# A change to a kernel

A Trainium2 kernel in Tile. Each change is traced through the code before it is run; then its result is given, and at the end why.

## The inputs

From the reference program:

~~~python
kernel_name = 'mk_sandwich_d2_jaxref_r4_fe0d1c'
~~~

The reference program's inputs, by name, type and shape:

~~~text
L0_attn_X: float32 [8, 512, 256]
L0_attn_Wq: float32 [512, 256]
L0_attn_Wk: float32 [512, 256]
L0_attn_Wv: float32 [512, 256]
L0_attn_Wo: float32 [256, 512]
L0_attn_lq1: float32 [16, 16]
L0_attn_lk1: float32 [16, 16]
L0_attn_lq2: float32 [16, 16]
L0_attn_lk2: float32 [16, 16]
L0_attn_rms_scale: float32 [32]
L0_ffn_wqkv: float32 [2, 256, 1536]
L0_ffn_q_scale: float32 [2, 64]
L0_ffn_k_scale: float32 [2, 64]
L0_ffn_wo: float32 [2, 512, 256]
L0_ffn_ln_g: float32 [2, 256]
L0_ffn_ln_b: float32 [2, 256]
L0_ffn_w1: float32 [2, 256, 1364]
L0_ffn_b1: float32 [2, 1364]
L0_ffn_w2: float32 [2, 682, 256]
L0_ffn_b2: float32 [2, 256]
L1_attn_Wqk_t: float32 [256, 256]
L1_attn_Wv_t: float32 [256, 256]
L1_attn_Wo_t: float32 [256, 256]
L1_attn_tau_t: float32 [16, 1, 1]
L1_attn_Wqk_c: float32 [256, 256]
L1_attn_Wv_c: float32 [256, 256]
L1_attn_Wo_c: float32 [256, 256]
L1_attn_tau_c: float32 [8, 1, 1]
L1_attn_ln1_w: float32 [256]
L1_attn_ln1_b: float32 [256]
L1_attn_ln2_w: float32 [256]
L1_attn_ln2_b: float32 [256]
L1_attn_gamma1: float32 [256]
L1_attn_gamma2: float32 [256]
L1_ffn_gate_w: float32 [256, 8]
L1_ffn_w1: float32 [8, 256, 512]
L1_ffn_b1: float32 [8, 512]
L1_ffn_ln1_g: float32 [8, 512]
L1_ffn_ln1_b: float32 [8, 512]
L1_ffn_w2: float32 [8, 512, 256]
L1_ffn_b2: float32 [8, 256]
L1_ffn_ln_g: float32 [256]
L1_ffn_ln_b: float32 [256]
~~~

## The kernel

This version passes the check below. Parts that the changes do not touch are left out, as marked.

~~~python
from contextlib import ExitStack
import numpy as np
import concourse.bass as bass
import concourse.tile as tile
from concourse import mybir
from concourse._compat import with_exitstack
F32 = mybir.dt.float32
BF16 = mybir.dt.bfloat16
AF = mybir.ActivationFunctionType
ALU = mybir.AluOpType
AX = mybir.AxisListType
PSUM = bass.MemoryType.PSUM
P = 128
NB = 8
NT = 4
S = P * NT
D = 256
DC = D // P
EPS = 1e-5
NEG = -3.0e38
AH = 16
FH = 8
FL = 2
HID = int(D * 4 * 2 / 3)
HCH = [(m, min(P, HID - m)) for m in range(0, HID, P)]
TH = 16
CH = 8
NE = 8
EH = 2 * D
EC = EH // P
PARTS = 2
CAP = NB // PARTS * S
TILES = 2 * CAP // P + NE
ROWS = NE * CAP + NE * P
C_WIDTHS = dict(ID=P, G=P, MASK=5 * P, BLK=P, ONE=P, TIE=NE * NE, K16=1, SA=1, SB=1, EPS=1, K0=1, H0=1, H1=1, B32=P, TRI=P,
                CAP=NE, STEP=CAP // P, TILE=TILES)
C_N = sum(C_WIDTHS.values())
(C_ID, C_G, C_MASK, C_BLK, C_ONE, C_TIE, C_K16, C_SA, C_SB, C_EPS, C_K0, C_H0, C_H1, C_B32, C_TRI,
 C_CAP, C_STEP, C_TILE) = np.cumsum([0] + list(C_WIDTHS.values())[:-1]).tolist()
def constants():
# ... lines 41 to 43 left out
    same = (p[:, None] // 32) == (p[None, :] // 32)
# ... lines 45 to 70 left out
    sc = base[None, :] ** power[:, None]
    cos, sin = np.cos(ang), np.sin(ang)
    r = np.stack([
        np.concatenate([cos * sc, cos * sc], -1) * f(8.0),
        np.concatenate([cos / sc, cos / sc], -1),
        np.concatenate([-sin * sc, sin * sc], -1) * f(8.0),
        np.concatenate([-sin / sc, sin / sc], -1),
    ]).astype(np.float32)
    r = np.ascontiguousarray(r.reshape(4, NT, P, 64).transpose(2, 0, 1, 3)).reshape(P, 4 * NT * 64)
    return c, r
class Between:
    def __init__(self):
        self.work = []
    def add(self, parts):
        self.work.append(parts)
    def __call__(self):
        if self.work and next(self.work[0], self) is self:
            self.work.pop(0)
    def end(self):
        while self.work:
            self()
class Net:
    def __init__(self, tc, a, out):
        self.tc, self.nc, self.a, self.out = tc, tc.nc, a, out
        self.flip = 0
    def begin(self, ctx):
        nc = self.nc
        keep = ctx.enter_context(self.tc.tile_pool(name="keep", bufs=1))
        self.const = keep.tile([P, C_N], F32, name="const", tag="const")
        nc.sync.dma_start(self.const, self.a["const"])
        self.ident = self.const[:, C_ID:C_ID + P]
        self.mhalf = keep.tile([P, 64], F32, name="mhalf", tag="mhalf")
        nc.gpsimd.memset(self.mhalf, -0.5)
        self.x = keep.tile([P, NB * NT, D], F32, name="x", tag="x")
        xin = self.a["L0_attn_X"].rearrange("b (t p) d -> p b t d", p=P)
        for b in range(NB):
            nc.sync.dma_start(self.x[:, b * NT:(b + 1) * NT, :], xin[:, b])
    def xb(self, b):
        return self.x[:, b * NT:(b + 1) * NT, :]
    def copy(self, out, in_):
        self.flip ^= 1
        if self.flip:
            self.nc.scalar.copy(out, in_)
        else:
            self.nc.vector.tensor_copy(out, in_)
    def power(self, out, in_, mul, add):
        nc = self.nc
        nc.gpsimd.tensor_scalar(out, in_, mul, add, ALU.mult, ALU.add)
        nc.gpsimd.tensor_tensor(out, out, self.mhalf[:, :out.shape[1]], ALU.pow)
    def norm(self, pool, srcs, outs):
        nc, n = self.nc, len(srcs)
        mv = pool.tile([P, n, 2], F32, name="mv", tag=f"mv{n}", bufs=3)
        st = pool.tile([P, n, 6], F32, name="st", tag=f"st{n}", bufs=3)
        for i, s in enumerate(srcs):
            nc.vector.bn_stats(st[:, i, :], s)
        for i in range(n):
            nc.vector.bn_aggr(mv[:, i, :], st[:, i, :])
        rs = pool.tile([P, n], F32, name="rs", tag=f"rs{n}", bufs=3)
        self.power(rs, mv[:, :, 1], 1.0, EPS)
        for i, (s, o) in enumerate(zip(srcs, outs)):
            nc.vector.tensor_scalar(o, s, mv[:, i, 0:1], rs[:, i:i + 1], ALU.subtract, ALU.mult)
    def norm_rows(self, pool, src, out):
        self.norm(pool, [src[:, t, :] for t in range(NT)], [out[:, t, :] for t in range(NT)])
    def turned(self, ps, src, dst, scale=None, bias=None):
        nc = self.nc
        for c in range(src.shape[2] // P):
            pt = ps.tile([P, S], F32, name="pt", tag="ps")
            for t in range(NT):
                nc.tensor.transpose(pt[:, t * P:(t + 1) * P], src[:, t, c * P:(c + 1) * P], self.ident)
            if scale is None:
                self.copy(dst[:, c, :], pt)
            else:
                nc.scalar.activation(dst[:, c, :], pt, AF.Identity, bias=bias[:, c:c + 1], scale=scale[:, c:c + 1])
    def mm(self, out, pairs):
        for i, (l, r) in enumerate(pairs):
            self.nc.tensor.matmul(out, lhsT=l, rhs=r, start=i == 0, stop=i == len(pairs) - 1)
    def project(self, ps, lhs, rhs, use, first=range(0, NT, 2)):
        for t0 in first:
            pp = ps.tile([P, 2, D], F32, name="pp", tag="ps")
            for t in range(2):
                self.mm(pp[:, t, :], list(zip(lhs(t0 + t), rhs)))
            use(t0, pp)
    def column(self, pool, src, n, tag):
        t = pool.tile([P, n], F32, name=tag, tag=tag)
        self.nc.sync.dma_start(t, src.rearrange("(c p) -> p c", p=P))
        return t
    def row(self, pool, src, n, tag):
        t = pool.tile([P, n], F32, name=tag, tag=tag)
        self.nc.sync.dma_start(t, src.partition_broadcast(P))
        return t
    def tok(self, t):
        return slice(t * P, (t + 1) * P)
    def load_diff(self, ctx):
        nc, a = self.nc, self.a
        w = ctx.enter_context(self.tc.tile_pool(name="wdiff", bufs=1))
        self.wq = w.tile([P, DC, 512], F32, name="wq", tag="wq")
        self.wk = w.tile([P, DC, 512], F32, name="wk", tag="wk")
        self.wv = w.tile([P, DC, 512], F32, name="wv", tag="wv")
        self.wo = w.tile([P, 4, D], F32, name="wo", tag="wo")
        for t, n in ((self.wv, "wvT"), (self.wq, "wqT"), (self.wk, "wkT"), (self.wo, "woT")):
            nc.sync.dma_start(t, a[n].rearrange("(c p) f -> p c f", p=P))
        rms = w.tile([P, 1], F32, name="rms", tag="rms")
# ... lines 173 to 177 left out
        for i in "12":
            q = w.tile([P, AH, 16], F32, name="lq" + i, tag="lq" + i)
            k = w.tile([P, AH, 16], F32, name="lk" + i, tag="lk" + i)
# ... lines 181 to 183 left out
            s = w.tile([P, AH], F32, name="ls" + i, tag="ls" + i)
# ... lines 185 to 187 left out
        nlam = w.tile([P, AH], F32, name="nlam", tag="nlam")
        nc.vector.tensor_sub(nlam, lam[1], lam[0])
        nc.vector.tensor_scalar_add(nlam, nlam, -0.8)
        self.nlam = w.tile([P, 4], F32, name="nlam4", tag="nlam4")
# ... lines 192 to 195 left out
    def spreads(self, pool):
        s = []
        for i in range(2):
            t = pool.tile([P, NT, 4, 32], F32, name=f"spread{i}", tag=f"spread{i}")
            self.nc.gpsimd.memset(t, 0.0)
            s.append(t)
        return s
    def maxima(self, ps, sp):
        pm = ps.tile([P, S], F32, name="pm", tag="ps")
        for t in range(NT):
            self.nc.tensor.transpose(pm[:, self.tok(t)], sp[:, t].rearrange("p g e -> p (g e)"), self.ident)
        return pm
    def diff(self, nb):
        with ExitStack() as ctx:
            pool = lambda n, b, **k: ctx.enter_context(self.tc.tile_pool(name=n, bufs=b, **k))
            wk, small = pool("d_wk", 2), pool("d_small", 4)
            big, ps = pool("d_big", 3, space=PSUM), pool("d_ps", 2, space=PSUM)
            nc = self.nc
            seqs, qk, es, pos, got, outs = {}, {}, {}, {}, {}, {}
            group = lambda g: slice(32 * g, 32 * g + 32)
            ones = self.const[:, C_ONE:C_ONE + 32]
            own = self.const[:, C_MASK:C_MASK + P].unsqueeze(1).to_broadcast([P, 2, P])
            column = lambda c: self.const[:, c:c + 1]
            def prepare(b):
                h = wk.tile([P, NT, D], F32, name="h", tag="h", bufs=1)
                self.norm_rows(small, self.xb(b), h)
                yield
                hT = wk.tile([P, DC, S], F32, name="hT", tag="hT")
                self.turned(ps, h, hT)
                v = wk.tile([P, NT, AH, 32], F32, name="v", tag="v")
                seqs[b] = hT, v
                yield
                for t in range(NT):
                    pv = ps.tile([P, AH, 32], F32, name="pv", tag="ps")
                    self.mm(pv.rearrange("p h e -> p (h e)"),
                            [(hT[:, c, self.tok(t)], self.wv[:, c, :]) for c in range(DC)])
                    nc.scalar.copy(v[:, t], pv)
                    yield
            def queries(n):
                b, r = divmod(n // 2, 4)
                hT = seqs[b][0]
                pq = ps.tile([P, S], F32, name="pq", tag="ps")
                self.mm(pq, [(self.wq[:, c, self.tok(r)], hT[:, c, :]) for c in range(DC)])
                for i, c in enumerate((C_H0, C_H1)):
                    q = wk.tile([P, S], F32, name=f"qT{i}", tag=f"qT{i}")
                    nc.scalar.activation(q, pq, AF.Copy, scale=column(c))
                    qk[n + i] = [q]
            def keys(n):
                b, r = divmod(n // 2, 4)
                hT = seqs[b][0]
                pk = ps.tile([P, S], F32, name="pk", tag="ps")
                self.mm(pk, [(self.wk[:, c, self.tok(r)], hT[:, c, :]) for c in range(DC)])
                for i, (c, one) in enumerate(((C_H0, C_K16), (C_H1, C_K0))):
                    k = wk.tile([P, S], F32, name=f"kT{i}", tag=f"kT{i}")
                    nc.scalar.activation(k, pk, AF.Identity, bias=column(one), scale=column(c))
                    qk[n + i].append(k)
            def slot(m, e):
                if m is not None:
                    n, t, g0 = m
                    qT, kT = qk[n]
                    w = (t + 1) * P
                    sc = big.tile([P, 2, S], F32, name="sc", tag="big")
                    for i in range(2):
                        g = group(g0 + i)
                        nc.tensor.matmul(sc[:, i, :w], lhsT=qT[g, self.tok(t)], rhs=kT[g, :w], start=True, stop=True)
                if e is not None:
                    n, k, h0 = e
                    qT, kT = qk[n]
                    if (n, k) not in es:
                        es[n, k] = wk.tile([P, 4, S - k * P], F32, name=f"e{k}", tag=f"e{k}")
                    x = es[n, k]
                    sa = big.tile([P, 2, S], F32, name="sa", tag="big")
                    for i in range(2):
                        g = group(h0 + i)
                        nc.tensor.matmul(sa[:, i, :S - k * P], lhsT=kT[g, self.tok(k)], rhs=qT[g, k * P:], start=True, stop=True)
                if m is not None:
                    n, t, g0 = m
                    nc.vector.tensor_add(sc[:, :, w - P:w], sc[:, :, w - P:w], own)
                    nc.vector.tensor_reduce(self.spread[n % 2][:, t, g0:g0 + 2, 0 if n % 2 else 16], sc[:, :, :w], AX.X, ALU.max, negate=True)
                if e is not None:
                    n, k, h0 = e
                    nc.scalar.activation(x[:, h0:h0 + 2, :], sa[:, :, :S - k * P], AF.Exp, scale=0.25)
                    if h0 == 0:
                        nc.gpsimd.affine_select(x[:, :, :P], x[:, :, :P], [[0, 4], [1, P]], ALU.is_ge, 0.0, base=0, channel_multiplier=-1)
            def lower(n):
                qT = qk[n][0]
                nc.vector.tensor_add(qT, qT, self.maxima(ps, self.spread[n % 2]))
            def values(n, k):
                b, r = divmod(n // 2, 4)
                if k == 0:
                    pos[n] = ps.tile([P, S], F32, name="po", tag="ps")
                x = es[n, k]
                for g in range(4):
                    nc.tensor.matmul(pos[n][group(g), k * P:], lhsT=seqs[b][1][:, k, 4 * r + g, :], rhs=x[:, g, :],
                                     start=k == 0, stop=k == NT - 1)
                if k:
                    y = es[n, 0][:, :, k * P:]
                    nc.gpsimd.tensor_add(y, y, es.pop((n, k)))
                if k == NT - 1:
                    got[n] = wk.tile([P, S], F32, name=f"oc{n % 2}", tag=f"oc{n % 2}")
                    if n % 2:
                        nc.scalar.activation(got[n], pos.pop(n), AF.Copy, scale=self.nlam[:, r:r + 1])
                    else:
                        nc.scalar.copy(got[n], pos.pop(n))
            def divide(n):
                b, r = divmod(n // 2, 4)
                x = es.pop((n, 0))
                pn = ps.tile([P, S], F32, name="pn", tag="ps")
                for g in range(4):
                    nc.tensor.matmul(pn[group(g), :], lhsT=ones, rhs=x[:, g, :], start=True, stop=True)
                rec = wk.tile([P, S], F32, name="rec", tag="rec")
                nc.scalar.activation(rec, pn, AF.Ln)
                nc.scalar.activation(rec, rec, AF.Exp, scale=-1.0)
                nc.vector.tensor_mul(got[n], got[n], rec)
                if n % 2:
                    between.add(heads(n // 2))
            def heads(m):
                b, r = divmod(m, 4)
                if r == 0:
                    outs[b] = wk.tile([P, 4, S], F32, name="oT", tag="oT", bufs=1)
                oc = got.pop(2 * m)
                nc.vector.tensor_add(oc, oc, got.pop(2 * m + 1))
                sq = wk.tile([P, S], F32, name="sq", tag="sq", bufs=1)
                nc.gpsimd.tensor_mul(sq, oc, oc)
                yield
                pr = ps.tile([P, S], F32, name="pr", tag="ps")
                self.mm(pr, [(self.const[:, C_B32:C_B32 + P], sq)])
                rs = wk.tile([P, S], F32, name="rs", tag="sq", bufs=1)
                nc.scalar.activation(rs, pr, AF.Ln, bias=column(C_EPS))
                nc.scalar.activation(rs, rs, AF.Exp, scale=-0.5)
                nc.gpsimd.tensor_mul(outs[b][:, r, :], oc, rs)
                if r == 3:
                    between.add(finish(b))
            def finish(b):
                oT = outs.pop(b)
                def add(t0, pp):
                    z = wk.tile([P, 2, D], F32, name="z", tag="z")
                    self.norm(small, [pp[:, t, :] for t in range(2)], [z[:, t, :] for t in range(2)])
                    xs = self.xb(b)[:, t0:t0 + 2, :]
                    nc.gpsimd.tensor_add(xs, xs, z)
                for t0 in range(0, NT, 2):
                    self.project(ps, lambda t: [oT[:, c, self.tok(t)] for c in range(4)], [self.wo[:, c, :] for c in range(4)], add, [t0])
                    yield
            between = Between()
            nc.scalar.preload_act_table_set("natural_log_exp_and_others")
            total = 8 * nb
            between.add(prepare(0))
            between.end()
            queries(0)
            keys(0)
            rows = (0, 3, 2, 1)
            def unit(s, o, tiles):
                n, j = divmod(s, 8)
                return (n, tiles[j // 2], o ^ 2 * (j % 2)) if 0 <= n < total else None
            for s in range(8 * (total + 2)):
                n, j = divmod(s, 8)
                slot(unit(s, 0, rows), unit(s - 10, 2, range(NT)))
                if j < 4 and 0 <= n - 2 < total:
                    values(n - 2, j)
                if j == 0 and 0 <= n - 1 < total:
                    lower(n - 1)
                if n % 8 == 2 and j == 4 and n // 8 + 1 < nb:
                    between.add(prepare(n // 8 + 1))
                if n % 2 and n + 1 < total:
                    if j == 4:
# ... lines 361 to 363 left out
                if j == 5 and 0 <= n - 2 < total:
                    divide(n - 2)
                if j in (1, 3, 7) or j in (4, 6) and n % 2 == 0:
                    between()
                qk.pop(n - 2, None) if j == 7 else None
            between.end()
    def load_projections(self, w, l):
        nc, a = self.nc, self.a
        g = {}
        g["qkv"] = w.tile([P, DC, 1536], F32, name=f"qkv{l}", tag="qkv")
        nc.sync.dma_start(g["qkv"], a["L0_ffn_wqkv"][l].rearrange("(c p) f -> p c f", p=P))
        g["rot"] = w.tile([P, 4, NT, 64], F32, name=f"rot{l}", tag="rot")
        nc.sync.dma_start(g["rot"].rearrange("p k t e -> p (k t e)"), a["rotary"])
        for k, n in ((0, "L0_ffn_q_scale"), (1, "L0_ffn_k_scale")):
            s = w.tile([P, 2, 64], F32, name=f"s{l}{k}", tag=f"s{k}")
            nc.sync.dma_start(s[:, 0, :], a[n][l].partition_broadcast(P))
            for i in range(2):
                nc.sync.dma_start(s[:, 1, 32 * i:32 * i + 32], a[n][l][32 - 32 * i:64 - 32 * i].partition_broadcast(P))
            for i in range(2):
                t = g["rot"][:, 2 * i + k]
                nc.gpsimd.tensor_mul(t, t, s[:, i, :].unsqueeze(1).to_broadcast([P, NT, 64]))
        return g
    def load_local(self, w, l):
        nc, a = self.nc, self.a
        g = {}
        g["wo"] = w.tile([P, 4, D], F32, name=f"lwo{l}", tag="wo")
        nc.sync.dma_start(g["wo"], a["L0_ffn_wo"][l].rearrange("(c p) f -> p c f", p=P))
        g["w1"] = w.tile([P, DC, 2 * HID], F32, name=f"lw1{l}", tag="w1")
        nc.sync.dma_start(g["w1"], a["L0_ffn_w1"][l].rearrange("(c p) f -> p c f", p=P))
        n, full = len(HCH), HID // P
        g["w2"] = w.tile([P, n, D], F32, name=f"lw2{l}", tag="w2")
        nc.sync.dma_start(g["w2"][:, :full, :], a["L0_ffn_w2"][l][:full * P].rearrange("(c p) f -> p c f", p=P))
        nc.sync.dma_start(g["w2"][:HID - full * P, full, :], a["L0_ffn_w2"][l][full * P:])
        g["b1"] = w.tile([P, 2, n], F32, name=f"lb1{l}", tag="b1")
# ... lines 398 to 407 left out
    def local(self, nb, early, first):
        with ExitStack() as ctx:
            pool = lambda n, b, **k: ctx.enter_context(self.tc.tile_pool(name=n, bufs=b, **k))
# ... lines 411 to 415 left out
            saved = [dram.tile([P, NT, D], F32, name=f"saved{b}", tag=f"saved{b}") for b in range(nb)]
            combos = [(l, b) for l in range(FL) for b in range(nb)]
            qkv, weights, sums, attended = {}, {}, {}, {}
            two = lambda name: big.tile([P, 2, S], F32, name=name, tag="big")
            def begin(b):
                nc.sync.dma_start(saved[b], self.xb(b))
                self.norm_rows(small, self.xb(b), self.xb(b))
            def flipped(src, dsts, scale=None, bias=None):
                pt = two("lpt")
                for c in range(DC):
                    for t in range(NT):
                        nc.tensor.transpose(pt[:, c, self.tok(t)], src[:, t, self.tok(c)], self.ident)
                for c, dst in enumerate(dsts):
                    if scale is None:
                        self.copy(dst, pt[:, c, :])
                    else:
                        nc.scalar.activation(dst, pt[:, c, :], AF.Identity, bias=bias[:, c:c + 1], scale=scale[:, c:c + 1])
            def rotated(c):
# ... lines 434 to 437 left out
                hT = wk.tile([P, DC, S + 1], F32, name="lhT", tag="hT")
                nc.gpsimd.memset(hT[:, 1, 0:1], 0.0)
                flipped(y, (hT[:, 0, 0:S], hT[:, 1, 1:S + 1]))
                qT = wk.tile([P, 4, S], F32, name="lqT", tag="qT")
                kT = wk.tile([P, 4, S], F32, name="lkT", tag="kT")
                v = wk.tile([P, NT, 512], F32, name="lv", tag="lv")
                qkv[c] = qT, kT, v
                rows = {}
                def heads(t):
                    pp = two("lqk")
                    for i in range(2):
                        self.mm(pp[:, i, :], [(hT[:, c, self.tok(t)], g["qkv"][:, c, i * 512:(i + 1) * 512]) for c in range(DC)])
                    pp = pp.rearrange("p i (h e) -> p i h e", e=64)
                    sq = wk.tile([P, 2, FH, 64], F32, name="lsq", tag="lsq")
                    nc.scalar.activation(sq, pp, AF.Square)
                    ss = small.tile([P, 2, FH], F32, name="ss", tag="ss")
                    nc.vector.tensor_reduce(ss, sq, AX.X, ALU.add)
                    sf = ss.rearrange("p i h -> p (i h)")
                    nc.vector.tensor_scalar_max(sf, sf, 1e-24)
                    nc.gpsimd.tensor_tensor(sf, sf, self.mhalf[:, :2 * FH], ALU.pow)
                    cos, sin = (g["rot"][:, 2 * k:2 * k + 2, t, :].unsqueeze(2) for k in range(2))
                    over = wk.tile([P, 2, FH, 64], F32, name="over", tag="lsq")
                    for lo, hi in ((0, 32), (32, 0)):
                        nc.vector.tensor_mul(over[:, :, :, lo:lo + 32], pp[:, :, :, hi:hi + 32],
                                             sin[:, :, :, lo:lo + 32].to_broadcast([P, 2, FH, 32]))
                    qk = wk.tile([P, 2, FH, 64], F32, name="qk", tag="qk")
                    nc.vector.tensor_mul(qk, pp, cos.to_broadcast([P, 2, FH, 64]))
                    nc.gpsimd.tensor_add(qk, qk, over)
                    nc.gpsimd.tensor_mul(qk, qk, ss.unsqueeze(3).to_broadcast([P, 2, FH, 64]))
                    rows[t] = qk
                def turn(t):
                    pt = two("lpt")
                    x = rows.pop(t).rearrange("p i h e -> p (i h e)")
                    for i in range(8):
                        nc.tensor.transpose(pt[:, i // 4, self.tok(i % 4)], x[:, self.tok(i)], self.ident)
                    for i, dst in enumerate((qT, kT)):
                        self.copy(dst[:, :, self.tok(t)], pt[:, i, :].rearrange("p (c q) -> p c q", q=P))
                def values(t0):
                    pv = two("lpv")
                    for i in range(2):
                        self.mm(pv[:, i, :], [(hT[:, c, self.tok(t0 + i)], g["qkv"][:, c, 1024:]) for c in range(DC)])
                    nc.scalar.copy(v[:, t0:t0 + 2, :], pv)
# ... lines 480 to 483 left out
            def scores(c, u):
# ... lines 485 to 493 left out
                p = wk.tile([P, 2, S], F32, name="lp", tag="lp")
                c1 = C_MASK + (P if j else 0)
                nc.vector.tensor_add(p[:, :, :n], sc[:, :, :n], self.const[:, c1:c1 + n].unsqueeze(1).to_broadcast([P, 2, n]))
                nm = small.tile([P, 2, 2], F32, name="lnm", tag="lnm")
# ... lines 498 to 502 left out
                rs = small.tile([P, 2, 2], F32, name="lrs", tag="lrs")
# ... lines 504 to 516 left out
            def turned(c, u):
                p = weights.pop((c, u))
                h, j = divmod(u, 2)
                if j == 0:
                    sums[c, h] = wk.tile([P, 2, 896], F32, name="lpT", tag="lpT")
                n = 384 if j == 0 else 512
                pt = two("lpt")
                for i in range(2):
                    for k in range(n // P):
                        nc.tensor.transpose(pt[:, i, self.tok(k)], p[:, i, self.tok(k)], self.ident)
                self.copy(sums[c, h][:, :, 384 * j:384 * j + n], pt[:, :, :n])
            def attend(c, h):
                v = qkv[c][2]
                if h == 0:
                    attended[c] = wk.tile([P, 4, S], F32, name="loT", tag="loT", bufs=1)
                pT = sums.pop((c, h))
                po = two("lpo")
                for t in range(NT):
                    for k in range(max(t - 1, 0), t + 1):
                        for i in range(2):
                            nc.tensor.matmul(po[64 * i:64 * i + 64, 0, self.tok(t)], lhsT=v[:, k, (2 * h + i) * 64:(2 * h + i) * 64 + 64],
                                             rhs=pT[:, i, self.tok(t + k)], start=k == max(t - 1, 0), stop=k == t)
                nc.scalar.copy(attended[c][:, h, :], po[:, 0, :])
            def gated(c):
# ... lines 541 to 549 left out
                hs = wk.tile([P, NT, D], F32, name="hs", tag="hs", bufs=1)
# ... lines 551 to 557 left out
                hT = wk.tile([P, DC, S + 1], F32, name="ghT", tag="hT")
                flipped(hs, (hT[:, 0, 0:S], hT[:, 1, 0:S]), g["g"], g["b"])
                u = wk.tile([P, len(HCH), S], F32, name="u", tag="u", bufs=1)
                yield
                for m, (m0, n) in enumerate(HCH):
# ... lines 563 to 565 left out
                    gl = wk.tile([P, S], F32, name="gl", tag="gl")
# ... lines 567 to 577 left out
                if l == FL - 1:
                    xs = wk.tile([P, NT, D], F32, name="lx", tag="hs", bufs=1)
# ... lines 580 to 613 left out
    def load_diffusion(self, ctx):
        nc, a = self.nc, self.a
        w = ctx.enter_context(self.tc.tile_pool(name="wdiffusion", bufs=1))
        g = self.dw = {}
        for k, n, f in (("qk", "wqktT", 512), ("v", "L1_attn_Wv_t", D), ("o", "L1_attn_Wo_t", D), ("cqk", "L1_attn_Wqk_c", D),
                        ("cv", "wvcT", D), ("co", "L1_attn_Wo_c", D)):
            g[k] = w.tile([P, DC, f], F32, name="dw" + k, tag="dw" + k)
# ... lines 621 to 624 left out
        with nc.allow_non_contiguous_dma(reason="scales"):
# ... lines 626 to 628 left out
            tau = w.tile([P, 4], F32, name="tau", tag="tau")
# ... lines 630 to 632 left out
            g["ct"] = w.tile([P, DC], F32, name="ctau", tag="ctau")
# ... lines 634 to 637 left out
        for k, c in (("sa", C_SA), ("sb", C_SB)):
            g[k] = w.tile([P, 4], F32, name="d" + k, tag="d" + k)
# ... lines 640 to 642 left out
        for i in range(2):
            t = w.tile([P, NT, TH, 32], F32, name=f"tv{i}", tag=f"tv{i}")
# ... lines 645 to 647 left out
    def diffusion(self, nb):
        with ExitStack() as ctx:
            pool = lambda n, b, **k: ctx.enter_context(self.tc.tile_pool(name=n, bufs=b, **k))
# ... lines 651 to 655 left out
            def prepare(b):
                y = wk.tile([P, NT, D], F32, name="ty", tag="ty", bufs=3)
                self.norm_rows(small, self.xb(b), y)
                h = wk.tile([P, NT, D], F32, name="th", tag="th", bufs=1)
                self.norm_rows(small, y, h)
                yield
                hT = wk.tile([P, DC, S], F32, name="thT", tag="thT")
                self.turned(ps, h, hT, g["g1"], g["b1"])
                state[b] = y, hT
                yield
                for t0 in range(0, NT, 2):
                    self.project(ps, lambda t: [hT[:, c, self.tok(t)] for c in range(DC)], [g["v"][:, c, :] for c in range(DC)],
                                 lambda t0, pp: nc.scalar.copy(self.tv[b % 2][:, t0:t0 + 2, :, 0:16],
                                                               pp.rearrange("p t (h e) -> p t h e", e=16)), [t0])
                    yield
            def queries(n):
                b, r = divmod(n, 4)
                hT = state[b][1]
                pp = ps.tile([P, S], F32, name="tqk", tag="ps")
                self.mm(pp, [(g["qk"][:, c, self.tok(r)], hT[:, c, :]) for c in range(DC)])
                kT = wk.tile([P, S], F32, name="tkT", tag="tkT", bufs=3)
                nc.scalar.activation(kT, pp, AF.Identity, bias=self.const[:, C_K16:C_K16 + 1])
                sq = wk.tile([P, S], F32, name="tsq", tag="tsq", bufs=1)
                nc.gpsimd.tensor_mul(sq, kT, kT)
                qT = wk.tile([P, S], F32, name="tqT", tag="tqT", bufs=3)
                nc.gpsimd.tensor_scalar(qT, kT, g["sa"][:, r:r + 1], g["sb"][:, r:r + 1], ALU.mult, ALU.add)
                qk[n] = qT, kT, sq
            def squares(n):
                qT, kT, sq = qk[n]
                pq = ps.tile([P, S], F32, name="tq2", tag="ps")
                self.mm(pq, [(self.const[:, C_G:C_G + P], sq)])
                nc.vector.tensor_add(kT, kT, pq)
            def lower(n):
                qT = qk[n][0]
                nc.vector.tensor_add(qT, qT, self.maxima(ps, self.spread[n % 2]))
            def slot(m, e):
                if m is not None:
                    n, t, g0 = m
                    qT, kT, _ = qk[n]
                    sc = big.tile([P, 2, S], F32, name="tsc", tag="big")
                    for i in range(2):
                        q = group(g0 + i)
                        nc.tensor.matmul(sc[:, i, :], lhsT=qT[q, self.tok(t)], rhs=kT[q, :], start=True, stop=True)
                if e is not None:
                    n, k, h0 = e
                    qT, kT, _ = qk[n]
                    if (n, k) not in es:
                        es[n, k] = wk.tile([P, 4, S], F32, name="te", tag="te", bufs=4)
                    sa = big.tile([P, 2, S], F32, name="tsa", tag="big")
                    for i in range(2):
                        q = group(h0 + i)
                        nc.tensor.matmul(sa[:, i, :], lhsT=kT[q, self.tok(k)], rhs=qT[q, :], start=True, stop=True)
                if m is not None:
                    n, t, g0 = m
                    nc.vector.tensor_reduce(self.spread[n % 2][:, t, g0:g0 + 2, 16], sc, AX.X, ALU.max, negate=True)
                if e is not None:
                    n, k, h0 = e
                    nc.scalar.activation(es[n, k][:, h0:h0 + 2, :], sa, AF.Exp)
            def sums(n, k):
                b, r = divmod(n, 4)
                if k == 0:
                    pos[n] = ps.tile([P, S], F32, name="tpo", tag="ps")
                e = es.pop((n, k))
                for i in range(4):
                    nc.tensor.matmul(pos[n][group(i), :], lhsT=self.tv[b % 2][:, k, 4 * r + i, :], rhs=e[:, i, :],
                                     start=k == 0, stop=k == NT - 1)
                if k == NT - 1:
                    oc = wk.tile([P, S], F32, name="toc", tag="toc")
                    nc.scalar.copy(oc, pos.pop(n))
                    outs[n] = oc
            def divide(n):
                b, r = divmod(n, 4)
                if r == 0:
                    outs["o", b] = wk.tile([P, NT, TH, 16], F32, name="to", tag="to")
                oc = outs.pop(n)
                pt = ps.tile([P, NT, 4, 32], F32, name="tpt", tag="ps")
                for t in range(NT):
                    nc.tensor.transpose(pt[:, t].rearrange("p h e -> p (h e)"), oc[:, self.tok(t)], self.ident)
                rec = small.tile([P, NT, 4], F32, name="trec", tag="trec")
                nc.vector.reciprocal(rec, pt[:, :, :, 16])
                nc.vector.tensor_mul(outs["o", b][:, :, 4 * r:4 * r + 4, :], pt[:, :, :, 0:16],
                                     rec.unsqueeze(3).to_broadcast([P, NT, 4, 16]))
            def finish(b):
                y = state.pop(b)[0]
                o = outs.pop(("o", b))
                oT = wk.tile([P, DC, S], F32, name="toT", tag="toT", bufs=1)
                self.turned(ps, o.rearrange("p t h e -> p t (h e)"), oT)
                yield
                def add(t0, pp):
                    nc.vector.tensor_add(y[:, t0:t0 + 2, :], y[:, t0:t0 + 2, :], pp)
                for t0 in range(0, NT, 2):
                    self.project(ps, lambda t: [oT[:, c, self.tok(t)] for c in range(DC)], [g["o"][:, c, :] for c in range(DC)], add, [t0])
                    yield
                h = wk.tile([P, NT, D], F32, name="th", tag="th", bufs=1)
                self.norm_rows(small, y, h)
                yield
                hT = wk.tile([P, DC, S], F32, name="chT", tag="chT", bufs=1)
                self.turned(ps, h, hT, g["g2"], g["b2"])
                yield
                qk = wk.tile([P, NT, D], F32, name="cqk", tag="cqk", bufs=1)
# ... lines 756 to 759 left out
                pd = ps.tile([P, DC, P], F32, name="cpd", tag="ps")
                for i in range(DC):
                    self.mm(pd[:, i, :], [(qk[:, t, self.tok(i)], qk[:, t, self.tok(i)]) for t in range(NT)])
                dot = small.tile([P, DC, P], F32, name="dot", tag="dot", bufs=1)
                nc.vector.tensor_copy(dot, pd)
                dg = small.tile([P, DC, P], F32, name="dg", tag="dg", bufs=1)
                nc.gpsimd.tensor_mul(dg, dot, self.ident.unsqueeze(1).to_broadcast([P, DC, P]))
                yield
                pr = ps.tile([P, DC, P], F32, name="cpr", tag="ps")
# ... lines 769 to 773 left out
                nm = small.tile([P, DC], F32, name="cnm", tag="cnm")
                nc.vector.tensor_reduce(nm, dot, AX.X, ALU.max, negate=True)
                rs = small.tile([P, DC], F32, name="crs", tag="crs")
# ... lines 777 to 781 left out
                pw = ps.tile([P, DC, D], F32, name="cpw", tag="ps")
                for i in range(DC):
                    self.mm(pw[:, i, :], [(dot[:, i, :], g["co"][:, i, :])])
                wc = wk.tile([P, DC, D], F32, name="wc", tag="wc", bufs=1)
                self.copy(wc, pw)
                yield
                pv = ps.tile([P, DC, D], F32, name="cpv", tag="ps")
                for i in range(DC):
                    self.mm(pv[:, i, :], [(g["cv"][:, c, self.tok(i)], wc[:, c, :]) for c in range(DC)])
                wv = wk.tile([P, DC, D], F32, name="wvc", tag="wvc", bufs=1)
# ... lines 792 to 826 left out
    def scratch(self, ctx):
        nc = self.nc
        dram = ctx.enter_context(self.tc.tile_pool(name="rows", bufs=1, space=bass.MemoryType.DRAM))
        self.rows = [[dram.tile([ROWS, D], F32, name=f"{n}rows{i}", tag=f"{n}rows{i}") for n in "xy"] for i in range(PARTS)]
    def clear_rows(self, ctx):
        nc = self.nc
        w = ctx.enter_context(self.tc.tile_pool(name="zero", bufs=1))
        z = w.tile([P, 4 * D], F32, name="zero", tag="zero")
        nc.gpsimd.memset(z, 0.0)
        for x in sum(self.rows, []):
            for r in range(0, ROWS, 4 * P):
                nc.sync.dma_start(x[r:r + 4 * P].rearrange("(p r) d -> p (r d)", r=4), z)
    def load_experts(self, ctx):
        nc, a = self.nc, self.a
        w = ctx.enter_context(self.tc.tile_pool(name="wexp", bufs=1))
        g = self.ew = {}
        g["gate"] = w.tile([P, DC, NE], F32, name="gate", tag="gate")
        nc.sync.dma_start(g["gate"], a["L1_ffn_gate_w"].rearrange("(c p) f -> p c f", p=P))
        g["w1"] = w.tile([P, NE, DC, EH], F32, name="ew1", tag="ew1")
        g["w2"] = w.tile([P, NE, EC, D], F32, name="ew2", tag="ew2")
        g["b"] = w.tile([P, NE, EH + D], F32, name="ebias", tag="ebias")
        g["n"] = w.tile([P, NE, 2, EC], F32, name="enorm", tag="enorm")
# ... lines 849 to 859 left out
    def experts(self, nb):
        with ExitStack() as ctx:
            pool = lambda n, b, **k: ctx.enter_context(self.tc.tile_pool(name=n, bufs=b, **k))
# ... lines 863 to 873 left out
            def row(c, n):
                return self.const[:, c:c + n]
            def gate(b):
                part = b // per
                xf = wk.tile([P, NT, D], F32, name="xf", tag="xf", bufs=NB)
                self.norm_rows(small, self.xb(b), xf)
                yield
                xT = wk.tile([P, DC, S], F32, name="xT", tag="xz")
                self.turned(ps, xf, xT)
                yield
                pg = ps.tile([P, NT, NE], F32, name="pg", tag="ps")
                for t in range(NT):
                    self.mm(pg[:, t, :], [(xT[:, c, self.tok(t)], g["gate"][:, c, :]) for c in range(DC)])
                nm = small.tile([P, NT], F32, name="enm", tag="enm")
                nc.vector.tensor_reduce(nm, pg, AX.X, ALU.max, negate=True)
                p = small.tile([P, NT, NE], F32, name="ep", tag="ep")
# ... lines 890 to 893 left out
                ahead = small.tile([P, NT, NE, NE], F32, name="ahead", tag="ahead", bufs=1)
                same = small.tile([P, NT, NE, NE], F32, name="same", tag="same", bufs=1)
# ... lines 896 to 899 left out
                rank = small.tile([P, NT, NE], F32, name="rank", tag="rank")
                nc.vector.tensor_reduce(rank, ahead, AX.X, ALU.add)
                yield
                sel = small.tile([P, NT, NE], F32, name="sel", tag="sel")
                nc.vector.tensor_scalar(sel, rank, 1.5, None, ALU.is_lt)
                run = small.tile([P, NT + 1, NE], F32, name="run", tag="run")
# ... lines 906 to 912 left out
                pp = ps.tile([P, NT, NE], F32, name="ppos", tag="ps")
                flat = lambda x: x.rearrange("p t e -> p (t e)")
                self.mm(flat(pp), [(row(C_TRI, P), flat(sel)), (row(C_ONE, P), flat(run[:, 0:NT, :]))])
                pos = small.tile([P, NT, NE], F32, name="pos", tag="pos")
                nc.vector.tensor_add(pos, pp, row(C_CAP, NE).unsqueeze(1).to_broadcast([P, NT, NE]))
                two = small.tile([P, 2, 2, NT, NE], F32, name="two", tag="two", bufs=2)
# ... lines 919 to 921 left out
                val = small.tile([P, 2, 2, NT], F32, name="val", tag="val", bufs=NB)
                nc.vector.tensor_reduce(val, two, AX.X, ALU.add)
                slots = small.tile([P, 2 * NT], mybir.dt.int32, name="slots", tag="slots", bufs=NB)
                nc.vector.tensor_copy(slots, val[:, 0].rearrange("p k t -> p (k t)"))
                den = small.tile([P, NT], F32, name="den", tag="den")
# ... lines 927 to 941 left out
            def table(part, run):
                pc = ps.tile([P, NE], F32, name="pcount", tag="ps")
                self.mm(pc, [(row(C_ONE, P), run[:, NT, :])])
                n = small.tile([P, NE], F32, name="count", tag="count", bufs=1)
                nc.vector.tensor_copy(n, pc)
                thr = row(C_STEP, CAP // P)
                over = small.tile([P, NE, CAP // P], F32, name="over", tag="eover", bufs=1)
                nc.vector.tensor_tensor(over, n.unsqueeze(2).to_broadcast([P, NE, CAP // P]),
                                        thr.unsqueeze(1).to_broadcast([P, NE, CAP // P]), ALU.is_gt)
                nt = small.tile([P, NE], F32, name="ntiles", tag="ntiles", bufs=1)
                nc.vector.tensor_reduce(nt, over, AX.X, ALU.add)
                m = small.tile([P, NE, NE], F32, name="upto", tag="upto", bufs=1)
                nc.vector.tensor_mul(m, tie, nt.unsqueeze(1).to_broadcast([P, NE, NE]))
                end = small.tile([P, NE], F32, name="end", tag="end", bufs=1)
                nc.vector.tensor_reduce(end, m, AX.X, ALU.add)
                nc.vector.tensor_add(end, end, nt)
                ge = small.tile([P, 2, TILES, NE], F32, name="past", tag="past", bufs=1)
# ... lines 959 to 962 left out
                es = small.tile([P, 2, TILES], F32, name="estart", tag="estart", bufs=1)
                nc.vector.tensor_reduce(es, ge, AX.X, ALU.add)
                f = small.tile([P, 4, TILES], F32, name="offsets", tag="offsets", bufs=1)
# ... lines 966 to 970 left out
                tables[part] = small.tile([P, 4, TILES], mybir.dt.int32, name="table", tag="table", bufs=2)
                nc.vector.tensor_copy(tables[part], f)
            def value(part, i, k, engine, top):
                return nc.values_load(tables[part][0:1, k, i:i + 1], engines=[engine], min_val=0, max_val=top,
                                      skip_runtime_bounds_check_because="the table's expert and row are bounded as they are made")
            def load(part, i):
                x = wk.tile([P, D], F32, name="ex", tag="ex", bufs=4)
                r = value(part, i, 0, mybir.EngineType.SP, ROWS - P)
                nc.sync.dma_start(x, self.rows[part][0][bass.ds(r, P), :])
                return x, r
            def hidden(part, i, x):
                pt = pst.tile([P, DC, P], F32, name="ext", tag="pst")
                for c in range(DC):
                    nc.tensor.transpose(pt[:, c, :], x[:, self.tok(c)], self.ident)
                xT = wk.tile([P, DC, P], F32, name="exT", tag="exT")
# ... lines 986 to 988 left out
                ph = psh.tile([P, EH], F32, name="ph", tag="psh")
                self.mm(ph, [(xT[:, c, :], w1[:, bass.ds(e + c * EH, EH)]) for c in range(DC)])
                h = wk.tile([P, EH], F32, name="eh", tag="eh", bufs=3)
# ... lines 992 to 994 left out
            def outer(part, i, r, h, e, eb):
                pt = pst.tile([P, EC, P], F32, name="eht", tag="pst")
# ... lines 997 to 999 left out
                hT = wk.tile([P, EC, P], F32, name="ehT", tag="ehT")
# ... lines 1001 to 1003 left out
                py = psy.tile([P, D], F32, name="py", tag="psy")
                self.mm(py, [(hT[:, c, :], w2[:, bass.ds(e + c * D, D)]) for c in range(EC)])
                y = wk.tile([P, D], F32, name="ey", tag="ey", bufs=3)
# ... lines 1007 to 1010 left out
            def finish(b):
                xf, slots, w = routes.pop(b)
                y = self.rows[b // per][1]
                got = []
                for k in range(2):
                    t2 = wk.tile([P, NT, D], F32, name="egot", tag="egot", bufs=2)
                    for t in range(NT):
                        nc.gpsimd.indirect_dma_start(t2[:, t, :], None, y[:, :],
                                                     bass.IndirectOffsetOnAxis(ap=slots[:, k * NT + t:k * NT + t + 1], axis=0))
                    got.append(t2)
                    yield
                for k in range(2):
                    for t in range(NT):
                        nc.vector.scalar_tensor_tensor(xf[:, t, :], got[k][:, t, :], w[:, k, t:t + 1], xf[:, t, :], ALU.mult, ALU.add)
                yield
                z = wk.tile([P, NT, D], F32, name="ez", tag="xz")
                self.norm_rows(small, xf, z)
                nc.gpsimd.tensor_mul(z, z, g["lg"].unsqueeze(1).to_broadcast([P, NT, D]))
                nc.gpsimd.tensor_add(z, z, g["lb"].unsqueeze(1).to_broadcast([P, NT, D]))
                yield
                self.norm_rows(small, z, z)
                nc.gpsimd.tensor_add(z, z, self.xb(b))
                nc.sync.dma_start(xout[:, b], z)
# ... lines 1034 to 1059 left out
def network(ctx: ExitStack, tc: tile.TileContext, a, out, nb=NB, parts=(1, 2, 3, 4)):
# ... lines 1061 to 1064 left out
    with ExitStack() as local:
        early = local.enter_context(tc.tile_pool(name="early", bufs=1))
# ... lines 1067 to 1091 left out
    def groups(w):
        n = w.shape[1] // 16
        p = np.zeros((w.shape[0], n, 32), w.dtype)
        p[:, :, :16] = w.reshape(w.shape[0], n, 16)
        return p.reshape(w.shape[0], n * 32)
# ... lines 1097 to 1105 left out
def kernel(**inputs):
# ... lines 1107 to 1110 left out
    for name, v in arrange(inputs).items():
        arrays[f"in_{name}_dram"] = v
        args[name] = nc.dram_tensor(f"in_{name}_dram", v.shape, mybir.dt.from_np(v.dtype), kind="ExternalInput").ap()
    out = nc.dram_tensor("out_0_dram", (NB, S, D), F32, kind="ExternalOutput").ap()
# ... lines 1115 to 1119 left out
~~~

## The check

Each version is built for the chip and then run in the instruction-level simulator with its race detector on. The run must end, and the outputs must be finite and agree with the reference within bounds. A version can fail by a data race, a semaphore race, a deadlock, NaN or inf, wrong values, a read of memory that it has not written, or a refusal by the build. The simulator fills memory that was never written with NaN and refuses most reads of bytes that still belong to an earlier tile. Tile gives a tile its slot at its first write; tiles of one tag take their slots in the order in which the code first writes them, while other ready work may be reordered; a deadlock over slots is found when the kernel is built.

## Change 1, to the kernel above

~~~diff
--- before.py
+++ after.py
@@ -81,8 +81,8 @@
 class Between:
     def __init__(self):
         self.work = []
-    def add(self, parts):
-        self.work.append(parts)
+    def add(self, parts, first=False):
+        self.work.insert(0 if first else len(self.work), parts)
     def __call__(self):
         if self.work and next(self.work[0], self) is self:
             self.work.pop(0)
@@ -209,28 +209,28 @@
         with ExitStack() as ctx:
             pool = lambda n, b, **k: ctx.enter_context(self.tc.tile_pool(name=n, bufs=b, **k))
             wk, small = pool("d_wk", 2), pool("d_small", 4)
-            big, ps = pool("d_big", 3, space=PSUM), pool("d_ps", 2, space=PSUM)
+            psm, pse, ps = (pool(n, b, space=PSUM) for n, b in (("d_psm", 2), ("d_pse", 1), ("d_ps", 2)))
             nc = self.nc
             seqs, qk, es, pos, got, outs = {}, {}, {}, {}, {}, {}
             group = lambda g: slice(32 * g, 32 * g + 32)
             ones = self.const[:, C_ONE:C_ONE + 32]
             own = self.const[:, C_MASK:C_MASK + P].unsqueeze(1).to_broadcast([P, 2, P])
             column = lambda c: self.const[:, c:c + 1]
-            def prepare(b):
+            def rows(b):
                 h = wk.tile([P, NT, D], F32, name="h", tag="h", bufs=1)
                 self.norm_rows(small, self.xb(b), h)
-                yield
+                between.add(prepare(b, h))
+            def prepare(b, h):
                 hT = wk.tile([P, DC, S], F32, name="hT", tag="hT")
                 self.turned(ps, h, hT)
                 v = wk.tile([P, NT, AH, 32], F32, name="v", tag="v")
                 seqs[b] = hT, v
-                yield
                 for t in range(NT):
+                    yield
                     pv = ps.tile([P, AH, 32], F32, name="pv", tag="ps")
                     self.mm(pv.rearrange("p h e -> p (h e)"),
                             [(hT[:, c, self.tok(t)], self.wv[:, c, :]) for c in range(DC)])
                     nc.scalar.copy(v[:, t], pv)
-                    yield
             def queries(n):
                 b, r = divmod(n // 2, 4)
                 hT = seqs[b][0]
@@ -254,7 +254,7 @@
                     n, t, g0 = m
                     qT, kT = qk[n]
                     w = (t + 1) * P
-                    sc = big.tile([P, 2, S], F32, name="sc", tag="big")
+                    sc = psm.tile([P, 2, S], F32, name="sc", tag="sc")
                     for i in range(2):
                         g = group(g0 + i)
                         nc.tensor.matmul(sc[:, i, :w], lhsT=qT[g, self.tok(t)], rhs=kT[g, :w], start=True, stop=True)
@@ -264,7 +264,7 @@
                     if (n, k) not in es:
                         es[n, k] = wk.tile([P, 4, S - k * P], F32, name=f"e{k}", tag=f"e{k}")
                     x = es[n, k]
-                    sa = big.tile([P, 2, S], F32, name="sa", tag="big")
+                    sa = pse.tile([P, 2, S], F32, name="sa", tag="sa")
                     for i in range(2):
                         g = group(h0 + i)
                         nc.tensor.matmul(sa[:, i, :S - k * P], lhsT=kT[g, self.tok(k)], rhs=qT[g, k * P:], start=True, stop=True)
@@ -287,11 +287,11 @@
                 x = es[n, k]
                 for g in range(4):
                     nc.tensor.matmul(pos[n][group(g), k * P:], lhsT=seqs[b][1][:, k, 4 * r + g, :], rhs=x[:, g, :],
-                                     start=k == 0, stop=k == NT - 1)
+                                     start=k == 0, stop=k == 2)
                 if k:
                     y = es[n, 0][:, :, k * P:]
                     nc.gpsimd.tensor_add(y, y, es.pop((n, k)))
-                if k == NT - 1:
+                if k == 2:
                     got[n] = wk.tile([P, S], F32, name=f"oc{n % 2}", tag=f"oc{n % 2}")
                     if n % 2:
                         nc.scalar.activation(got[n], pos.pop(n), AF.Copy, scale=self.nlam[:, r:r + 1])
@@ -308,16 +308,15 @@
                 nc.scalar.activation(rec, rec, AF.Exp, scale=-1.0)
                 nc.vector.tensor_mul(got[n], got[n], rec)
                 if n % 2:
-                    between.add(heads(n // 2))
-            def heads(m):
+                    oc = got.pop(n - 1)
+                    nc.vector.tensor_add(oc, oc, got.pop(n))
+                    sq = wk.tile([P, S], F32, name="sq", tag="sq", bufs=1)
+                    nc.gpsimd.tensor_mul(sq, oc, oc)
+                    between.add(heads(n // 2, oc, sq), first=True)
+            def heads(m, oc, sq):
                 b, r = divmod(m, 4)
                 if r == 0:
                     outs[b] = wk.tile([P, 4, S], F32, name="oT", tag="oT", bufs=1)
-                oc = got.pop(2 * m)
-                nc.vector.tensor_add(oc, oc, got.pop(2 * m + 1))
-                sq = wk.tile([P, S], F32, name="sq", tag="sq", bufs=1)
-                nc.gpsimd.tensor_mul(sq, oc, oc)
-                yield
                 pr = ps.tile([P, S], F32, name="pr", tag="ps")
                 self.mm(pr, [(self.const[:, C_B32:C_B32 + P], sq)])
                 rs = wk.tile([P, S], F32, name="rs", tag="sq", bufs=1)
@@ -326,46 +325,54 @@
                 nc.gpsimd.tensor_mul(outs[b][:, r, :], oc, rs)
                 if r == 3:
                     between.add(finish(b))
+                return
+                yield
             def finish(b):
                 oT = outs.pop(b)
-                def add(t0, pp):
+                for t0 in range(0, NT, 2):
+                    pp = ps.tile([P, 2, D], F32, name="pp", tag="ps")
+                    for t in range(2):
+                        if t0 + t:
+                            yield
+                        self.mm(pp[:, t, :], [(oT[:, c, self.tok(t0 + t)], self.wo[:, c, :]) for c in range(4)])
                     z = wk.tile([P, 2, D], F32, name="z", tag="z")
                     self.norm(small, [pp[:, t, :] for t in range(2)], [z[:, t, :] for t in range(2)])
                     xs = self.xb(b)[:, t0:t0 + 2, :]
                     nc.gpsimd.tensor_add(xs, xs, z)
-                for t0 in range(0, NT, 2):
-                    self.project(ps, lambda t: [oT[:, c, self.tok(t)] for c in range(4)], [self.wo[:, c, :] for c in range(4)], add, [t0])
-                    yield
             between = Between()
             nc.scalar.preload_act_table_set("natural_log_exp_and_others")
             total = 8 * nb
-            between.add(prepare(0))
+            rows(0)
             between.end()
             queries(0)
             keys(0)
-            rows = (0, 3, 2, 1)
+            tiles = (0, 3, 2, 1)
             def unit(s, o, tiles):
                 n, j = divmod(s, 8)
                 return (n, tiles[j // 2], o ^ 2 * (j % 2)) if 0 <= n < total else None
-            for s in range(8 * (total + 2)):
+            order = ((2, (0,)), (3, (1, 3)), (4, (2,)))
+            for s in range(8 * (total + 3)):
                 n, j = divmod(s, 8)
-                slot(unit(s, 0, rows), unit(s - 10, 2, range(NT)))
-                if j < 4 and 0 <= n - 2 < total:
-                    values(n - 2, j)
+                slot(unit(s, 0, tiles), unit(s - 10, 2, range(NT)))
                 if j == 0 and 0 <= n - 1 < total:
                     lower(n - 1)
+                if j == 1 and 0 <= n - 3 < total:
+                    divide(n - 3)
+                for at, ks in order:
+                    if j == at and 0 <= n - 2 < total:
+                        for k in ks:
+                            values(n - 2, k)
                 if n % 8 == 2 and j == 4 and n // 8 + 1 < nb:
-                    between.add(prepare(n // 8 + 1))
+                    rows(n // 8 + 1)
                 if n % 2 and n + 1 < total:
-                    if j == 4:
+                    if j == 5:
                         queries(n + 1)
                     if j == 6:
                         keys(n + 1)
-                if j == 5 and 0 <= n - 2 < total:
-                    divide(n - 2)
-                if j in (1, 3, 7) or j in (4, 6) and n % 2 == 0:
+                if j == 7 or j > 4 and n % 2 == 0:
                     between()
-                qk.pop(n - 2, None) if j == 7 else None
+                if j == 7:
+                    qk.pop(n - 2, None)
             between.end()
     def load_projections(self, w, l):
         nc, a = self.nc, self.a
~~~

### Trace

1. Hunks in order.
- `Between.add` gains `first`, which inserts at index 0 instead of appending.
- PSUM pools: `big` (3 slots of `[P,2,S]`) becomes `psm` (2 slots) and `pse` (1 slot); `ps` keeps 2.
- `prepare(b)` is split: `rows(b)` fills `h` (tag `h`, bufs=1) at once and appends `prepare(b, h)`. The yields move.
- `sc` goes to tag `sc`, `sa` to tag `sa`.
- `values`: `stop` and the copy-out move from k==3 to k==2.
- `divide`: the sum of the two `got` tiles and `sq` (tag `sq`, bufs=1) move here; `heads` is inserted first and has no working yield.
- `finish`: the projection is written out, with yields inside an open `pp` (tag `ps`).
- Main loop: `tiles`, `order`, `total + 3`, `divide(n - 3)` at j=1, `rows` at j=4, queries at j=5, and `between()` at j=7 or at j in 5, 6, 7 of even n.

2. PSUM space. `[P,2,512]` F32 is 4 KiB, two banks. `psm` takes 4 banks, `pse` 2 and `ps` 2, which makes 8. The old total was 6 + 2 = 8. The Trainium skill's PSUM page gives 8 banks. It fits. In one `slot` call `sc` and `sa` are in separate pools, and each is released by the `tensor_reduce` or `activation` of the same call. One `sa` slot only serialises.

3. Is every `e` tile complete before `values` reads it? `unit(s - 10, 2, range(NT))` writes (n,k) at s = 8n+10+2k with h0=2 and at the next s with h0=0. For k=3 that is 8n+16 and 8n+17. `order` runs k=0 at 8n+18, k=1 and 3 at 8n+19, and k=2 at 8n+20. All tiles are written by then. The k=0 matmul has `start=True` over the full width and k=2 comes last with `stop=k == 2`, so the accumulation is sound in the order 0, 1, 3, 2. The additions into `es[n, 0]` follow its k=0 matmul. This closes.

4. Does `es[n, 0]` outlive its two slots? `divide(n)` pops it at s = 8(n+3)+1 = 8n+25. `es[n+2, 0]` is first written at 8(n+2)+10 = 8n+26. The last reader is one step ahead, so two slots suffice. `e1` is read by 8n+19 and `e2` by 8n+20, both before their own tags return. `got[n]` is written at 8n+20 and `divide(n)` is at 8n+25. An odd n reads `got[n-1]`, divided 8 steps earlier. Closed.

5. Does each generator finish in time? Calls of `between()`: three in an even n (j=5, 6, 7), one in an odd n (j=7). `prepare` takes 5 calls: hT, then t=0, 1, 2, 3. `heads` takes 1, since `return` precedes `yield`. `finish` takes 4: pp0 half 0; pp0 half 1 with its norm; pp1 half 0; pp1 half 1 with its norm.
Queue for the first sequences:
- n=2, j=4: `prepare(1)` appended; calls at n=2 j=5, 6, 7, then n=3 j=7. n=4, j=1 puts `heads(0)` in front: j=5 runs it, j=6 ends `prepare(1)`.
- n=6 and n=8: `heads(1)` and `heads(2)` at j=5.
- n=10, j=1: `divide(7)` inserts `heads(3)`. j=4: `rows(2)` appends `prepare(2)`. j=5: `heads(3)` has r=3 and appends `finish(0)` behind `prepare(2)`. j=6, 7: prepare calls 1, 2.
- n=11, j=7: prepare call 3.
- n=12, j=1: `divide(9)` inserts `heads(4)` in front. j=5: `heads(4)`. j=6, 7: prepare calls 4, 5.
- n=13, j=7: `finish(0)` call 1.
- n=14, j=1: `divide(11)` inserts `heads(5)`. j=5: `heads(5)`. j=6, 7: finish calls 2, 3.
- n=15, j=7: finish call 4.
`queries(16)` is at n=15, j=5, and `prepare(2)` ended at n=12, so `seqs[2]` exists. Preparation is in time.

6. Does `heads(4)` run while `oT` of sequence 0 is still needed? It has m=4, so `b, r = 1, 0`, and it executes `outs[b] = wk.tile([P, 4, S], F32, name="oT", tag="oT", bufs=1)`, then `nc.gpsimd.tensor_mul(outs[b][:, r, :], oc, rs)`. That is the first write of oT(1), at n=12, j=5. The readers of oT(0) are the matmuls of `finish(0)`, at n=13 j=7 through n=15 j=7. With one slot, oT(1) gets none until the last of those matmuls is done. In the old code `heads(3)` ended at n=10, j=1 and `finish(0)` finished at n=10, j=6, ahead of `heads(4)`, so this overlap is new.

7. Is that only a delay, since other ready work may go ahead? Follow what the stalled `tensor_mul` holds. Its operand is `rs`, `tag="sq", bufs=1`, written in `heads(4)`. The next tile of that tag is `sq` of `divide(11)` at n=14, j=1: `sq = wk.tile(... tag="sq", bufs=1)` then `nc.gpsimd.tensor_mul(sq, oc, oc)`. It cannot be written while `rs` awaits its reader. Then `heads(5)` at n=14, j=5 does `self.mm(pr, [(..., sq)])`, the first write of `pr`, tag `ps`. So `pr` waits too.

8. Can `finish(0)` complete without `pr`? pp0 is first written at n=13, j=7, before `pr` in the code, and its second half is not a first write, so calls 1 and 2 can run. pp1 is first written in call 3, at n=14, j=7, after `pr` at j=5, and both have tag `ps`. First writes within a tag follow code order, so pp1 waits for `pr`. The cycle is: oT(1) waits for the pp1 matmuls that read oT(0); pp1 waits for `pr`; `pr` waits for `sq`(11); `sq` waits for release of `rs`(4); `rs` waits for its `tensor_mul` into oT(1). No engine timing breaks it.

9. Does it depend on the number of sequences? It needs `prepare(2)` ahead of `finish(0)`, so nb at least 3. `NB = 8` and `network` has `nb=NB`; its body is left out in part. With nb=8 the case occurs at n=12.

10. Remaining: pp0 stays open from n=13, j=7 to n=14, j=6, leaving one `ps` slot for `pm`, `pn`, `po` and `pr`. `po` is opened at j=2 and closed at j=4 with no other `ps` tile between, so this alone only serialises. Two halves in one bank are complete groups one after the other, so the second `start` harms nothing. Popping index 0 after `heads` appends `finish` removes `heads` itself. `qk.pop(n - 2)` at j=7 follows the last use at j=1. The names `rows` and `tiles` do not clash.

11. Weighing: arithmetic, read order and space hold. The one fault is the slot cycle over `oT`, `sq` and `ps`, certain on every schedule that keeps code order within a tag, and met while the kernel is built, before any value is computed. The forecast is a deadlock.

Verdict before the run: it deadlocks (chance of passing: 5 in 100).

### Result

The version deadlocked.

~~~text
DeadlockException: Deadlock detected!
Tile qkv1_13319 (needed by I-13320, InstDMACopy from kernel.py::381) is waiting for a slot of tag 'qkv' of pool 'early' (bufs=1); all of that tag's slots are held by qkv0_269.
Tile rot1_13321 (needed by I-13322, InstDMACopy from kernel.py::383) is waiting for a slot of tag 'rot' of pool 'early' (bufs=1); all of that tag's slots are held by rot0_271.
Tile h_3884 (needed by I-3898, InstTensorScalarPtr from kernel.py::131) is waiting for a slot of tag 'h' (without tag= or offset=, a tile's tag is its name) of pool 'd_wk' (bufs=1); all of that tag's slots are held by h_2763.
Tile mv_7248 (needed by I-7254, InstBNStatsAggregate from kernel.py::127) is waiting for a slot of tag 'mv4' of pool 'd_small' (bufs=3); all of that tag's slots are held by mv_3885, mv_5006, mv_6127.
Tile oT_1949 (needed by I-1955, InstTensorTensor from kernel.py::325) is waiting for a slot of tag 'oT' (without tag= or offset=, a tile's tag is its name) of pool 'd_wk' (bufs=1); all of that tag's slots are held by oT_876.
Tile sq_2156 (needed by I-2157, InstTensorTensor from kernel.py::314) is waiting for a slot of tag 'sq' (without tag= or offset=, a tile's tag is its name) of pool 'd_wk' (bufs=1); all of that tag's slots are held by rs_1952.
Tile oc0_2208 (needed by I-2209, InstTensorCopy from kernel.py::299) is waiting for a slot of tag 'oc0' (without tag= or offset=, a tile's tag is its name) of pool 'd_wk' (bufs=2); all of that tag's slots are held by oc0_1640, oc0_1937.
If the tiles on a line above must be live at the same time, raise bufs= for their tag or give some of them another tag.
  line 1122, in kernel: with tile.TileContext(nc) as tc:
~~~

## Trying a fix

Steps 6 to 8 found this cycle: oT_1949, held off by oT_876, blocks sq_2156 behind rs_1952. A repair must put finish(b) ahead of the queued prepare. Index 1 does so while leaving the running heads at index 0 for `self.work.pop(0)`, without another buffer.

~~~diff
--- before.py
+++ after.py
@@ -325,5 +325,5 @@
                 nc.gpsimd.tensor_mul(outs[b][:, r, :], oc, rs)
                 if r == 3:
-                    between.add(finish(b))
+                    between.work.insert(1, finish(b))
                 return
                 yield
~~~

finish(0) now takes calls at n=10 j=6, 7, n=11 j=7 and n=12 j=6. heads(4) still precedes the fourth, but pp1 already has its slot, so its matmuls can release oT(0). prepare(2) starts at n=12 j=7, before queries(16), and ends at n=15 j=7, before values at n=18. The new risk is pp1 open across pm, pn, po and pr; these close one after another in the other ps slot. No second cycle is seen. Chance of passing: 88 in 100.

The patched version passed the check.

The pass confirms that moving `finish(b)` ahead of the queued `prepare` cures the deadlock; the patched version was not run on a chip. The patch keeps every buffer count and gives up the earlier start of `prepare(2)`, which moves from n=10, j=6 to n=12, j=7. The try says that a repair "must" put `finish(b)` ahead of the queued `prepare`, which is too strong: a second `oT` slot is another place to mend, though its SBUF space is not shown.

## Why change 1 failed

The rule, from the check's description, is that a tile gets its slot at its first write and that tiles of one tag are first written in code order. With `bufs=1`, every reader of the old `oT` must therefore be able to finish without anything that waits for the new one. Before the change, `finish(0)` was through before `heads(4)`, so the two never met. The patched version lets only the fourth call follow `heads(4)`, and that call needs no new `ps` slot.

On a chip. The build stops while the instructions are being ordered, so no program exists and nothing reaches a chip.

The trace in hindsight. The forecast was right. Step 6 decided it, by placing `heads(4)` before the readers of sequence 0's `oT`; steps 7 and 8 closed the cycle. The message confirms the `oT` and `sq` waits, and the pass of the patched version, which changes only the queue position of `finish(b)`, confirms that the order in step 6 set the cycle off. The `ps` order in step 8 is not named by the message and rests on the printed code. Step 10 says that the open pp0 "alone only serialises", which holds, but the trace never noted the further `oc0` wait, which leaves `po` of n=12 holding a `ps` slot. Step 9 leaned on the partly left-out `network` for nb=8; the blocked tile of tag `mv4` is likely that of a late sequence, which agrees with it.

To carry over. When a change reorders deferred work in a queue, list for each tag the last reader of the tile that must give up its slot (with bufs=1 the previous tile, with more slots an earlier one) against the first write of the tile that takes it, and follow what the stalled instruction's other operands hold in their own tags.
